# A change to a kernel

A Trainium2 kernel in raw Bass. Each change is traced through the code before it is run; then its result is given, and at the end why.

## The inputs

From the reference program:

~~~python
kernel_name = 'mk_adj_resnorm_d2_adj_r2_43e054'
_drawn_inputs = setup_inputs
def setup_inputs(seed: int=0):
    np.random.seed(seed)
    _w = jnp.asarray
    def _rec_inputs():
        import jax
        import jax.numpy as jnp
        _gk = jax.random.key(seed)
        x = -9.806e-05 + 1 * jax.random.normal(jax.random.fold_in(_gk, 1), (4096, 64), jnp.float32)
        _w = (1.0 + jnp.arange(4096, dtype=jnp.float32)) ** (-0.5)
        _w = _w / _w.mean()
        _pij = jnp.clip(0.00195312 * _w[:, None] * _w[None, :], 0.0, 1.0)
        _a = jax.random.uniform(jax.random.fold_in(_gk, 2), (4096, 4096)) < _pij
        adj = _a.astype(jnp.int32)
        return (x, adj)
    x, adj = _rec_inputs()
    def _L0_gnn_setup():
        import jax, jax.numpy as jnp
        import numpy as np
        ALPHA = 0.2
        NEG_BIG = -9000000000000000.0
        key = jax.random.key(seed)
        k1, k2, k3, k4, k5 = jax.random.split(key, 5)
        N, M, F_in, F_out = (4096, 4096, 64, 64)
        item_embs = jax.random.normal(k1, (N, F_in), dtype=jnp.float32)
        entity_embs = jax.random.normal(k2, (M, F_in), dtype=jnp.float32)
        adj = jax.random.randint(k3, (N, M), 0, 2, dtype=jnp.int32)
        W = jax.random.normal(k4, (F_in, F_out), dtype=jnp.float32)
        a = jax.random.normal(k5, (2 * F_out, 1), dtype=jnp.float32)
        return {'item_embs': item_embs, 'entity_embs': entity_embs, 'adj': adj, 'W': W, 'a': a}
    _L0_gnn_all = _L0_gnn_setup()
    _L0_gnn_in = {k: v for k, v in _L0_gnn_all.items() if k in ('entity_embs', 'W', 'a')}
    del _L0_gnn_all
    def _L1_gnn_setup():
        import jax, jax.numpy as jnp
        import numpy as np
        N = 4096
        F_IN = 64
        F_OUT = 64
        ALPHA = 0.2
        NEG_INF = -9000000000000000.0
        key = jax.random.key(seed)
        k1, k2, k3, k4 = jax.random.split(key, 4)
        h = jax.random.normal(k1, (N, F_IN), dtype=jnp.float32)
        adj = jax.random.randint(k2, (N, N), 0, 2, dtype=jnp.int32)
        W = jax.random.normal(k3, (F_OUT, F_IN), dtype=jnp.float32) * (1.0 / np.sqrt(F_IN))
        a = jax.random.normal(k4, (2 * F_OUT,), dtype=jnp.float32) * (1.0 / np.sqrt(2 * F_OUT))
        return {'h': h, 'adj': adj, 'W': W, 'a': a}
    _L1_gnn_all = _L1_gnn_setup()
    _L1_gnn_in = {k: v for k, v in _L1_gnn_all.items() if k in ('W', 'a')}
    del _L1_gnn_all
    return {'x': x, 'adj': adj, 'L0_gnn_entity_embs': _L0_gnn_in['entity_embs'], 'L0_gnn_W': _L0_gnn_in['W'], 'L0_gnn_a': _L0_gnn_in['a'], 'L1_gnn_W': _L1_gnn_in['W'], 'L1_gnn_a': _L1_gnn_in['a']}
def setup_inputs(seed=0):
    import zlib
    import numpy as np
    out = dict(_drawn_inputs(seed))
    spreads = {}
    factors = {}
    for name, (base, spread) in spreads.items():
        noise = np.random.default_rng([zlib.crc32(name.encode()), seed]).standard_normal(out[name].shape)
        drawn = base * np.exp(spread * noise) if base else spread * noise
        out[name] = jnp.asarray(drawn.astype(out[name].dtype))
    for name, factor in factors.items():
        out[name] = (out[name] * factor).astype(out[name].dtype)
    return out
~~~

## The kernel

This version passes the check below. Parts that the changes do not touch are left out, as marked.

~~~python
from contextlib import ExitStack
import concourse.bass as bass
from concourse import mybir
ALU = mybir.AluOpType
ACT = mybir.ActivationFunctionType
AX = mybir.AxisListType
F32 = mybir.dt.float32
BF16 = mybir.dt.bfloat16
I32 = mybir.dt.int32
U8 = mybir.dt.uint8
P = 128
SLOPE = 0.2
# ... lines 13 to 20 stand in the diff
    GW = GT * P
    C = -(-N // 3)
    CHUNKS = [(c, min(c + C, N)) for c in range(0, N, C)]
    BANK = 512
    VW = F + 1
    SIX = 6
    LEAD = 3 * GT
    TURN_AT = (6, 10, 14, 18, 22, 26)
    with ExitStack() as ctx:
        def sb(name, shape, dt):
            return ctx.enter_context(nc.sbuf_tensor(name, shape, dt))
        def sem(name):
            return ctx.enter_context(nc.semaphore(name))
        absent = sb("absent", [P, 2 * GT, N], BF16)
        edges = sb("edges", [P, 3, C], I32)
        d_row = sb("d_row", [P, N], F32)
        s_row = sb("s_row", [P, 2, GW], F32)
        probs = sb("probs", [P, 2, GW], F32)
        nodes = sb("nodes", [P, T, VW], F32)
        entities = sb("entities", [P, T, VW], F32)
# ... lines 41 to 44 left out
        u_rows = sb("u_rows", [P, GW], BF16)
        attended = sb("attended", [P, GT, VW], F32)
        tmp = sb("tmp", [P, 2, GT, F], F32)
        tmp_a, tmp_b = tmp[:, 0, :, :], tmp[:, 1, :, :]
        acc_sb = tmp[0:VW, :, :, :].rearrange("p a k f -> p (a k f)")
        ident = sb("ident", [P, P], F32)
        ident_b = sb("ident_b", [P, P], BF16)
        minus_big = sb("minus_big", [P, P], BF16)
        ones = sb("ones", [P, P], F32)
        pick = sb("pick", [P, P], BF16)
        value_sum = sb("value_sum", [P, VW], F32)
        d_col = sb("d_col", [P, 2, T], F32)
        nd8_col = sb("nd8_col", [P, 2, T], F32)
        s_col = sb("s_col", [P, 2, T], F32)
        s8_col = sb("s8_col", [P, 2, T], F32)
        low = sb("low", [P, 4, GT], F32)
        lowest = sb("lowest", [P, GT], F32)
        empty = sb("empty", [P, 2, GT], F32)
        guards = sb("guards", [P, 4, GT], F32)
        u_parts = sb("u_parts", [P, GT, 3], BF16)
        dens = sb("dens", [P, 2, GT], F32)
        stats = sb("stats", [P, 4, GT], F32)
# ... lines 67 to 88 stand in the diff
        consts_made = sem("consts_made")
        ones_made = sem("ones_made")
        reps_made = sem("reps_made")
        weights_done = sem("weights_done")
        weights_kept = sem("weights_kept")
        row_turner_made = sem("row_turner_made")
        turned_done = sem("turned_done")
        turned_kept = sem("turned_kept")
        node_done = sem("node_done")
        node_kept = sem("node_kept")
# ... lines 99 to 101 left out
        sum_kept = sem("sum_kept")
# ... lines 103 to 111 left out
        rows_kept = sem("rows_kept")
        filled = sem("filled")
        scored = sem("scored")
        exped = sem("exped")
        used = sem("used")
        acc_kept = sem("acc_kept")
        acc_turned = sem("acc_turned")
        attended_made = sem("attended_made")
        den_made = sem("den_made")
# ... lines 121 to 128 stand in the diff
        square_made = sem("square_made")
        finish_step = sem("finish_step")
        spread_var_made = sem("spread_var_made")
        last_scale_made = sem("last_scale_made")
        var_made = sem("var_made")
# ... lines 134 to 139 stand in the diff
            if c < 6:
                return misc[:, 1, :], misc[:, 0, 0:8]
            return work[0][:, (c - 6) * BANK:(c - 5) * BANK], acc[:, c - 6, 0:8]
        def by_tile(a):
            return a.rearrange("(t p) f -> p t f", p=P)
        @block.sync
        def _(sp):
            for to, frm in ((w0T_sb, w0T), (a_sb[:, 0, :], a0), (w1_sb, w1), (a_sb[:, 1, :], a1),
                            (w1T_sb, w1T)):
                sp.dma_start(to, frm).then_inc(weights_in, 16)
            sp.dma_start(eT_sb, eT).then_inc(columns_in, 16)
            def load_tile(layer, t, first):
                for c, (a, b) in enumerate(CHUNKS):
                    if not first:
                        sp.wait_ge(chunk_masked, 3 * T * layer + 3 * t + c - 2)
# ... lines 155 to 167 stand in the diff
            for g in range(G):
                sp.wait_ge(normed, G + g + 1)
                sp.dma_start(by_tile(out)[:, g * GT:(g + 1) * GT, :],
                             results[1][:, g * GT:(g + 1) * GT, 0:F]).then_inc(stored, 16)
            sp.wait_ge(stored, 16 * G)
        @block.gpsimd
        def _(pool):
            steps = [0]
            def mine(ins):
                steps[0] += 1
                ins.then_inc(pool_step, 1)
                pool.wait_ge(pool_step, steps[0])
            mine(pool.memset(ident[:, :], 0.0))
            mine(pool.affine_select(out=ident[:, :], in_=ident[:, :], compare_op=ALU.not_equal,
                                    fill=1.0, base=0, pattern=[[-1, P]], channel_multiplier=1))
# ... lines 183 to 204 stand in the diff
                                   ALU.mult).then_inc(cols_made, 1)
            def diagonal(layer, g):
                n = layer * G + g
                if n >= 2:
                    pool.wait_ge(scored, T * (n - 1))
                pool.tensor_tensor(
                    s_row[:, n % 2, :].rearrange("p (k q) -> p k q", k=GT),
                    ident[:, :].unsqueeze(1).to_broadcast([P, GT, P]),
                    s8_col[:, layer, g * GT:(g + 1) * GT].unsqueeze(2).to_broadcast([P, GT, P]),
# ... lines 214 to 219 stand in the diff
                to = results[layer][:, g * GT:(g + 1) * GT, 0:F]
                pool.wait_ge(attended_made, n + 1)
                pool.wait_ge(sum_kept, layer + 1)
                mine(pool.tensor_tensor(
                    tmp_a[:, :, :], value_sum[:, 0:F].unsqueeze(1).to_broadcast([P, GT, F]),
                    wide(empty[:, n % 2, :]), ALU.mult))
                mine(pool.tensor_tensor(tmp_b[:, :, :], attended[:, :, 0:F], tmp_a[:, :, :], ALU.add))
                pool.wait_ge(den_made, 2 * (n + 1))
                mine(pool.tensor_tensor(tmp_a[:, :, :], tmp_b[:, :, :], wide(dens[:, 1, :]), ALU.mult))
                h, other = tmp_a, tmp_b
                if layer == 0:
                    mine(pool.tensor_tensor(tmp_b[:, :, :], tmp_a[:, :, :], here, ALU.add))
                    h, other = tmp_b, tmp_a
                pool.tensor_scalar(other[:, :, :], h[:, :, :], 0.0, None, ALU.min).then_inc(neg_made, 1)
# ... lines 234 to 249 stand in the diff
                for g in range(G):
                    if g + 1 < G:
# ... lines 252 to 255 left out
                pool.tensor_tensor(stats[:, 1, :], stats[:, 3, :], half_neg[:, :],
                                   ALU.pow).then_inc(last_scale_made, 1)
        @block.scalar
        def _(act):
            def mask_chunk(layer, t, k, c):
                a, b = CHUNKS[c]
                act.wait_ge(chunk_in[c], 16 * T * layer + 16 * (t + 1))
                nc.scalar.activation(absent[:, k, a:b], edges[:, c, 0:b - a],
                                     ACT.Relu, bias=1.0, scale=-1.0).then_inc(chunk_masked, 1)
            def exp_step(layer, g, jt, slot, wait_used):
                n = layer * G + g
                act.wait_ge(scored, n * T + jt + 1)
                if wait_used:
                    act.wait_ge(used, n * T + jt - 1)
                nc.scalar.copy(values_now[:, slot, :], values[layer][:, bass.ds(jt, 1), :]
                               .rearrange("p a f -> p (a f)"))
                nc.scalar.activation(probs[:, slot, :], work[slot][:, :], ACT.Exp,
                                     bias=d_col[:, layer, bass.ds(jt, 1)]).then_inc(exped, 1)
            def keep_node1(c):
                tiles = slice(4 * c, 4 * c + 4)
# ... lines 276 to 284 stand in the diff
                               ).then_inc(spread_kept, 1)
            def keep_rows(n):
                act.wait_ge(rows_done, n + 1)
                at = 64 * (n % 2)
                nc.scalar.copy(u_rows[at:at + 3, :], misc[0:3, :, :].rearrange("p a b -> p (a b)")
                               ).then_inc(rows_kept, 1)
            def keep_sum(layer):
                act.wait_ge(sum_done, layer + 1)
                nc.scalar.copy(value_sum[:, :], acc[:, 1, 0:VW]).then_inc(sum_kept, 1)
            def keep_acc(n):
# ... lines 295 to 302 stand in the diff
                               misc[:, :, 0:4 * VW]).then_inc(attended_made, 1)
            def exp_neg(layer, g):
                n = layer * G + g
                act.wait_ge(neg_made, n + 1)
                it = tmp_a if layer == 0 else tmp_b
                nc.scalar.activation(it[:, :, :], it[:, :, :], ACT.Exp).then_inc(neg_exped, 1)
            def group(layer, g):
# ... lines 310 to 313 left out
                if incoming and nxt >= 2:
                    act.wait_ge(filled, T * (nxt - 1))
# ... lines 316 to 345 left out
                with act.Fori(2, GT // 2) as q:
                    six(q, {})
                with act.Fori(LEAD // 2, T // 2 - 1) as q:
                    for i in range(2):
                        exp_step(layer, g, q * 2 + i, i, True)
                exp_step(layer, g, T - 2, 0, True)
# ... lines 352 to 361 stand in the diff
                keep_sum(layer)
                keep_rows(layer * G)
# ... lines 364 to 366 left out
                keep_attended(layer * G + G - 1)
                exp_neg(layer, G - 1)
# ... lines 369 to 374 stand in the diff
            dve.memset(pick[:, :], 0.0).then_inc(ones_made, 1)
            dve.memset(u_rows[:, :], 0.0).then_inc(ones_made, 1)
            dve.wait_ge(ones_made, 3)
# ... lines 378 to 393 stand in the diff
            dve.memset(turner[F:VW, F:VW], 1.0).then_inc(row_turner_made, 1)
            dve.memset(entities[:, :, F:VW], 1.0).then_inc(ones_made, 1)
            dve.memset(nodes[:, :, F:VW], 1.0).then_inc(ones_made, 1)
            pieces = [0]
            def lowest_of_piece(n, k, piece, start, end, probs_free=False):
                dve.wait_ge(chunk_masked, 3 * (n * GT + k) + -(-end // C))
# ... lines 400 to 407 left out
            def lowest_of_group(count):
                for piece in range(1, count):
                    dve.wait_ge(row_low, pieces[0])
                    before = low[:, 0, :] if piece == 1 else lowest[:, :]
                    ins = dve.tensor_tensor(lowest[:, :], before, low[:, piece, :], ALU.min)
                    if piece < count - 1:
                        ins.then_inc(row_low, 1)
                        pieces[0] += 1
                ins.then_inc(lowest_made, 1)
            guard_steps = [0]
            def guard(layer, g):
                n = layer * G + g
                s = s_col[:, layer, g * GT:(g + 1) * GT]
                highest, m, u, rest = (guards[:, i, :] for i in range(4))
                def mine(ins):
                    guard_steps[0] += 1
                    ins.then_inc(guard_step, 1)
                    dve.wait_ge(guard_step, guard_steps[0])
                dve.wait_ge(lowest_made, n + 1)
                if n >= 1:
                    dve.wait_ge(rows_done, n)
                dve.tensor_scalar(empty[:, n % 2, :], lowest[:, :], 0.5, None,
                                  ALU.is_gt).then_inc(empty_made, 1)
                mine(dve.scalar_tensor_tensor(out=highest, in0=lowest[:, :], scalar=-1.0 / SHRINK,
                                              in1=s, op0=ALU.mult, op1=ALU.add))
                mine(dve.scalar_tensor_tensor(out=m, in0=highest, scalar=SLOPE, in1=highest,
                                              op0=ALU.mult, op1=ALU.max))
                dve.scalar_tensor_tensor(out=u_parts[:, :, 0], in0=s, scalar=SLOPE, in1=m,
                                         op0=ALU.mult, op1=ALU.subtract)
                mine(dve.scalar_tensor_tensor(out=u, in0=s, scalar=SLOPE, in1=m,
                                              op0=ALU.mult, op1=ALU.subtract))
                dve.tensor_tensor(u_parts[:, :, 1], u, u_parts[:, :, 0], ALU.subtract)
                mine(dve.tensor_tensor(rest, u, u_parts[:, :, 0], ALU.subtract))
                dve.tensor_tensor(u_parts[:, :, 2], rest, u_parts[:, :, 1],
                                  ALU.subtract).then_inc(parts_made, 1)
            def score_step(layer, g, jt):
                n = layer * G + g
                step = n * T + jt
                dve.wait_ge(filled, step + 1)
                dve.scalar_tensor_tensor(out=work[jt % 2][:, :], in0=s_row[:, n % 2, :],
                                         scalar=nd8_col[:, layer, jt:jt + 1], in1=work[jt % 2][:, :],
                                         op0=ALU.max, op1=ALU.add).then_inc(scored, 1)
            def denominator(layer, g):
                n = layer * G + g
                dve.wait_ge(attended_made, n + 1)
                dve.scalar_tensor_tensor(out=dens[:, 0, :], in0=empty[:, n % 2, :], scalar=float(N),
                                         in1=attended[:, :, F], op0=ALU.mult,
                                         op1=ALU.add).then_inc(den_made, 1)
                dve.wait_ge(den_made, 2 * n + 1)
                dve.reciprocal(dens[:, 1, :], dens[:, 0, :]).then_inc(den_made, 1)
# ... lines 458 to 468 stand in the diff
                dve.wait_ge(turned_done, c + 1)
                dve.tensor_copy(d_row[0:F, c * BANK:(c + 1) * BANK],
                                turned_place(c)).then_inc(turned_kept, 1)
            def spread_sum(layer):
                dve.wait_ge(sum_col_done, layer + 1)
                dve.tensor_scalar(sum_rep, ones[0:VW, :], acc[0:VW, 0, 0:1], None,
                                  ALU.mult).then_inc(sum_rep_made, 1)
            finish_steps = [0]
            def mine(ins):
                finish_steps[0] += 1
                ins.then_inc(finish_step, 1)
                dve.wait_ge(finish_step, finish_steps[0])
            def wide(column, width=F):
                return column.unsqueeze(2).to_broadcast([P, GT, width])
            def finish_last(layer):
                n = layer * G + G - 1
                here = nodes[:, (G - 1) * GT:T, 0:F]
                to = results[layer][:, (G - 1) * GT:T, 0:F]
# ... lines 487 to 494 left out
                h, other = tmp_a, tmp_b
                if layer == 0:
                    mine(dve.tensor_tensor(tmp_b[:, :, :], tmp_a[:, :, :], here, ALU.add))
                    h, other = tmp_b, tmp_a
                dve.tensor_scalar(other[:, :, :], h[:, :, :], 0.0, None, ALU.min).then_inc(neg_made, 1)
                mine(dve.scalar_tensor_tensor(out=h[:, :, :], in0=h[:, :, :], scalar=0.0, in1=here,
                                              op0=ALU.max, op1=ALU.add))
                dve.wait_ge(neg_exped, n + 1)
# ... lines 503 to 525 stand in the diff
                    for c in range(N // BANK):
                        dve.wait_ge(node_done, c + 1)
                        dve.tensor_scalar(d_row[:, c * BANK:(c + 1) * BANK],
                                          work[c // 2 % 2][:, c % 2 * BANK:(c % 2 + 1) * BANK],
                                          -SHRINK, None, ALU.mult).then_inc(node_kept, 1)
                    dve.wait_ge(node_kept, 8)
# ... lines 532 to 541 stand in the diff
                    n = layer * G + g
                    dve.wait_ge(spread_kept, n + 1)
                    for jt in range(T):
# ... lines 545 to 560 stand in the diff
                            if jt == T - 13:
                                dve.wait_ge(node_kept, 8 + 3)
                            if jt == T - 5:
                                dve.wait_ge(node_kept, 8 + 5)
                            if T - 13 <= jt:
                                piece, k = divmod(jt - (T - 13), GT)
                                lowest_of_piece(G, k, piece, CUTS[piece], CUTS[piece + 1])
                if layer == 0:
                    dve.wait_ge(node_kept, 8 + 6)
# ... lines 570 to 572 left out
                if layer == 0:
                    keep_turned(6)
                    keep_turned(7)
                    for k in range(GT):
                        lowest_of_piece(G, k, 2, CUTS[2], CUTS[3], True)
# ... lines 578 to 584 stand in the diff
        @block.tensor
# ... lines 586 to 599 stand in the diff
                for c in range(N // BANK):
                    if c >= 4:
                        pe.wait_ge(node_kept, c - 3)
# ... lines 603 to 608 stand in the diff
                    pe.wait_ge(consts_made, 1)
                if 0 < c < 7:
                    pe.wait_ge(node_kept, 8 + c)
                pe.wait_ge(attended_made, G - 1 if c < 6 else G)
                pe.wait_ge(lowest_made, G)
                for i in range(4):
                    last = pe.transpose(turned_place(c)[:, i * P:(i + 1) * P],
                                        nodes[:, 4 * c + i, 0:F], ident[:, :])
                last.then_inc(turned_done, 1)
# ... lines 618 to 637 stand in the diff
                          ident[0:VW, 0:VW] if layer == 0 else turner[:, :],
                          start=True, stop=True).then_inc(sum_done, 1)
            def spread(n):
                pe.wait_ge(diag_made, n + 1)
# ... lines 642 to 648 stand in the diff
                                     start=True, stop=True)
                last.then_inc(spread_done, 1)
            def rows(n):
                pe.wait_ge(parts_made, n + 1)
                pe.wait_ge(spread_kept, n + 1)
                for k in range(GT):
# ... lines 655 to 663 stand in the diff
                    pe.matmul(work[slot][:, cols], pick[mine, :], u_rows[mine, cols],
                              start=True, stop=False)
                    for k in range(4 * b, 4 * b + 4):
                        last = pe.matmul(work[slot][:, k * P:(k + 1) * P],
                                         absent[:, (n % 2) * GT + k, bass.ds(jt * P, P)],
                                         minus_big[:, :], start=False, stop=(k % 4 == 3))
                last.then_inc(filled, 1)
# ... lines 671 to 682 stand in the diff
                    if n < G:
                        last = pe.transpose(to, mine, ident[0:VW, 0:VW])
                    else:
                        last = pe.matmul(to, mine, turner[:, :], start=True, stop=True)
                last.then_inc(acc_turned, 1)
# ... lines 688 to 712 stand in the diff
                        tasks[12], tasks[T - 2] = (spread, n + 1), (rows, n + 1)
                    if n == G - 1:
                        for c, at in enumerate(TURN_AT):
                            tasks[at], tasks[at + 2] = (turn_nodes, c), (node1, c)
                    done = 4
                    for at in sorted({*tasks, T}):
                        if at > done:
                            steps(n, done, at)
                        if at in tasks:
                            task, what = tasks[at]
                            task(what)
                        done = at
                for jt in range(T - 2, T):
                    use(layer * G + G - 1, jt, jt % 2, False)
                turn_acc(layer * G + G - 1)
                if layer == 0:
                    for c in (6, 7):
# ... lines 730 to 735 stand in the diff
    from concourse import mybir as _mybir
    from concourse.bass_utils import run_bass_kernel_spmd as _run
    nc = _bacc.Bacc("TRN2", target_bir_lowering=False, num_devices=1)
# ... lines 739 to 746 stand in the diff
    arrays, args = {}, []
    for name, a in given.items():
        a = _np.ascontiguousarray(a)
        arrays[f"in_{name}_dram"] = a
        args.append(nc.dram_tensor(f"in_{name}_dram", a.shape, _mybir.dt.from_np(a.dtype),
                                   kind="ExternalInput").ap())
    out = nc.dram_tensor("out_dram", x.shape, _mybir.dt.from_np(x.dtype), kind="ExternalOutput").ap()
    two_attention_layers(nc, *args, out)
    return _run(nc, [arrays], core_ids=[0]).results[0]["out_dram"]
~~~

## The check

Each version is built for the chip and then run in the instruction-level simulator with its race detector on. The run must end, and the outputs must be finite and agree with the reference within bounds. A version can fail by a data race, a semaphore race, a deadlock, NaN or inf, wrong values, a read of memory that it has not written, or a refusal by the build. The simulator fills memory that was never written with NaN and refuses most reads of bytes that still belong to an earlier tile.

## Change 1, to the kernel above

~~~diff
--- before.py
+++ after.py
@@ -13,8 +13,8 @@
 EPS = 1e-5
 SHRINK = 2.0 ** -40
 BIG = 2.0 ** 60
-def two_attention_layers(nc, x, adj, e, eT, w0T, a0, w1, w1T, a1, out):
-    N, F = x.shape
+def two_attention_layers(nc, adj, eT, xT, w0T, a0, w1, w1T, a1, out):
+    F, N = xT.shape
     T = N // P
     GT = 8
     G = T // GT
@@ -67,22 +67,20 @@
         half_neg = sb("half_neg", [P, GT], F32)
         w0T_sb, w1_sb, w1T_sb = tmp_b[0:F, 0, :], tmp_b[0:F, 1, :], tmp_b[0:F, 3, :]
         a_sb = tmp_b[0:F, 2, 0:4].rearrange("f (l c) -> f l c", l=2)
-        a_rep = tmp_a[0:F, 0:6, :].rearrange("f (l h) c -> f l (h c)", l=3)
+        a_rep = tmp_a[0:F, 0:4, :].rearrange("f (l h) c -> f l (h c)", l=2)
         sum_rep = tmp_a[0:VW, 0:2, :].rearrange("f a b -> f (a b)")
         w_rep = [tmp_b[0:F, 4:6, :].rearrange("f a b -> f (a b)"),
                  sb("w_rep", [F, P], F32)[:, :]]
         w_cols = sb("w_cols", [F, 2], F32)
-        w_row = sb("w_row", [P, 2, F], F32)
+        w_wide = sb("w_wide", [F, 2, VW], F32)
         turner = sb("turner", [VW, VW], F32)
         work = [ctx.enter_context(nc.psum_tensor(f"work{i}", [P, GW], F32)) for i in range(2)]
         acc = ctx.enter_context(nc.psum_tensor("acc", [P, 2, BANK], F32))
         misc = ctx.enter_context(nc.psum_tensor("misc", [P, 2, BANK], F32))
         eT_sb = absent[0:F, GT:GT + 2, :].rearrange("p a b -> p (a b)").bitcast(F32)
-        weighed = probs[:, 1, :].rearrange("p (s k f) -> p s k f", s=2, k=GT)
+        xT_sb = absent[0:F, GT + 2:GT + 4, :].rearrange("p a b -> p (a b)").bitcast(F32)
         spare = probs[:, 0, :].bitcast(U8).rearrange("p (s c) -> p s c", s=2)
         weights_in = sem("weights_in")
-        entities_in = sem("entities_in")
-        nodes_in = sem("nodes_in")
         columns_in = sem("columns_in")
         chunk_in = [sem(f"chunk_in{i}") for i in range(3)]
         chunk_masked = sem("chunk_masked")
@@ -121,8 +119,8 @@
         neg_made = sem("neg_made")
         neg_exped = sem("neg_exped")
         y_made = sem("y_made")
-        weighed_made = sem("weighed_made")
-        col_sums = sem("col_sums")
+        tiles_done = sem("tiles_done")
+        tiles_kept = sem("tiles_kept")
         empty_made = sem("empty_made")
         guard_step = sem("guard_step")
         mean_made = sem("mean_made")
@@ -134,6 +132,8 @@
         normed = sem("normed")
         stored = sem("stored")
         block = ctx.enter_context(nc.Block())
+        def tiles_place(i):
+            return (acc, misc)[i // 2 % 2][:, i % 2, 0:4 * VW].rearrange("p (t f) -> p t f", t=4)
         def turned_place(c):
             return misc[0:F, 0 if c < 6 else c - 6, :]
         def node1_places(c):
@@ -155,13 +155,8 @@
                     sp.dma_start(edges[:, c, 0:b - a], adj[bass.ds(t * P, P), a:b]
                                  ).then_inc(chunk_in[c], 16)
             load_tile(0, 0, True)
-            with sp.Fori(1, 4) as t:
-                load_tile(0, t, False)
-            sp.dma_start(nodes[:, :, 0:F], by_tile(x)).then_inc(nodes_in, 16)
-            with sp.Fori(4, 6) as t:
-                load_tile(0, t, False)
-            sp.dma_start(entities[:, :, 0:F], by_tile(e)).then_inc(entities_in, 16)
-            with sp.Fori(6, T) as t:
+            sp.dma_start(xT_sb, xT).then_inc(columns_in, 16)
+            with sp.Fori(1, T) as t:
                 load_tile(0, t, False)
             with sp.Fori(0, T) as t:
                 load_tile(1, t, False)
@@ -183,22 +178,11 @@
             mine(pool.tensor_copy(ident_b[:, :], ident[:, :]))
             mine(pool.tensor_scalar(minus_big[:, :], ident[:, :], -BIG, None, ALU.mult))
             pool.memset(half_neg[:, :], -0.5).then_inc(consts_made, 1)
-            def weigh():
-                pool.wait_ge(weights_kept, 1)
-                for i in range(2 * G):
-                    which, rows = (1, nodes) if i < G else (0, entities)
-                    pool.wait_ge(nodes_in if i < G else entities_in, 16)
-                    if i >= 2:
-                        pool.wait_ge(col_sums, i - 1)
-                    pool.tensor_tensor(
-                        weighed[:, i % 2, :, :], rows[:, i % G * GT:(i % G + 1) * GT, 0:F],
-                        w_row[:, which, :].unsqueeze(1).to_broadcast([P, GT, F]),
-                        ALU.mult).then_inc(weighed_made, 1)
             def columns(layer):
                 if layer == 0:
-                    pool.wait_ge(col_sums, 2 * G)
+                    pool.wait_ge(tiles_kept, 16)
                 else:
-                    pool.wait_ge(node_kept, 16)
+                    pool.wait_ge(node_kept, 8 + 9)
                 mine(pool.tensor_scalar(s8_col[:, layer, :], s_col[:, layer, :], 1 - SLOPE, None,
                                         ALU.mult))
                 pool.tensor_scalar(nd8_col[:, layer, :], d_col[:, layer, :], -(1 - SLOPE), None,
@@ -214,6 +198,13 @@
                     ALU.mult).then_inc(diag_made, 1)
             def wide(column):
                 return column.unsqueeze(2).to_broadcast([P, GT, F])
+            def row_sums(rows, stat):
+                width = F // 2
+                while width > 1:
+                    mine(pool.tensor_tensor(tmp_a[:, :, 0:width], rows[:, :, 0:width],
+                                            rows[:, :, width:2 * width], ALU.add))
+                    rows, width = tmp_a, width // 2
+                mine(pool.tensor_tensor(stats[:, stat, :], rows[:, :, 0], rows[:, :, 1], ALU.add))
             def finish(layer, g):
                 n = layer * G + g
                 here = nodes[:, g * GT:(g + 1) * GT, 0:F]
@@ -234,16 +225,15 @@
                 mine(pool.tensor_scalar(h[:, :, :], h[:, :, :], 0.0, -1.0, ALU.max, ALU.add))
                 pool.wait_ge(neg_exped, n + 1)
                 mine(pool.tensor_tensor(h[:, :, :], h[:, :, :], other[:, :, :], ALU.add))
-                pool.tensor_tensor(to, here, h[:, :, :], ALU.add).then_inc(y_made, 1)
-                pool.wait_ge(mean_made, n + 1)
+                mine(pool.tensor_tensor(to, here, h[:, :, :], ALU.add))
+                row_sums(to, 0)
                 mine(pool.tensor_scalar(stats[:, 1, :], stats[:, 0, :], 1.0 / F, None, ALU.mult))
                 mine(pool.tensor_tensor(to, to, wide(stats[:, 1, :]), ALU.subtract))
-                pool.tensor_tensor(tmp_a[:, :, :], to, to, ALU.mult).then_inc(square_made, 1)
-                pool.wait_ge(var_made, n + 1)
+                mine(pool.tensor_tensor(tmp_b[:, :, :], to, to, ALU.mult))
+                row_sums(tmp_b, 2)
                 mine(pool.tensor_scalar(stats[:, 3, :], stats[:, 2, :], 1.0 / F, EPS, ALU.mult, ALU.add))
                 mine(pool.tensor_tensor(stats[:, 1, :], stats[:, 3, :], half_neg[:, :], ALU.pow))
                 pool.tensor_tensor(to, to, wide(stats[:, 1, :]), ALU.mult).then_inc(normed, 1)
-            weigh()
             for layer in range(2):
                 columns(layer)
                 diagonal(layer, 0)
@@ -276,9 +266,20 @@
                 act.wait_ge(node_done, 8 + c + 1)
                 d_all, got = node1_places(c)
                 got = got.rearrange("p (t c) -> p t c", t=4)
-                nc.scalar.mul(d_row[:, c * BANK:(c + 1) * BANK], d_all, -SHRINK)
+                ins = nc.scalar.mul(d_row[:, c * BANK:(c + 1) * BANK], d_all, -SHRINK)
+                if c >= 6:
+                    ins.then_inc(node_kept, 1)
+                    return
                 nc.scalar.copy(d_col[:, 1, tiles], got[:, :, 0])
                 nc.scalar.copy(s_col[:, 1, tiles], got[:, :, 1]).then_inc(node_kept, 1)
+            def keep_last_cols():
+                act.wait_ge(node_done, 8 + 9)
+                for c in (6, 7):
+                    tiles = slice(4 * c, 4 * c + 4)
+                    got = node1_places(c)[1].rearrange("p (t c) -> p t c", t=4)
+                    nc.scalar.copy(d_col[:, 1, tiles], got[:, :, 0])
+                    last = nc.scalar.copy(s_col[:, 1, tiles], got[:, :, 1])
+                last.then_inc(node_kept, 1)
             def keep_spread(n):
                 act.wait_ge(spread_done, n + 1)
                 nc.scalar.copy(s_row[:, n % 2, :], misc[:, :, :].rearrange("p a b -> p (a b)")
@@ -295,8 +296,9 @@
                 act.wait_ge(used, T * (n + 1))
                 if n > 0:
                     act.wait_ge(normed, n)
-                nc.scalar.copy(acc_sb, acc[0:VW, :, :].rearrange("p a b -> p (a b)")
-                               ).then_inc(acc_kept, 1)
+                for b in range(2):
+                    nc.scalar.copy(acc_sb[:, b * BANK:(b + 1) * BANK],
+                                   acc[0:VW, b, :]).then_inc(acc_kept, 1)
             def keep_attended(n):
                 act.wait_ge(acc_turned, n + 1)
                 nc.scalar.copy(attended[:, :, :].rearrange("p (a k) f -> p a (k f)", a=2),
@@ -352,10 +354,23 @@
                 if g + 1 < G:
                     keep_rows(n + 1)
                 exp_step(layer, g, T - 1, 1, True)
-            with act.Fori(0, GT) as k:
+            def keep_tiles(i):
+                tiles = slice(i % 8 * 4, i % 8 * 4 + 4)
+                to, col = ((entities, d_col), (nodes, s_col))[i // 8]
+                act.wait_ge(tiles_done, i + 1)
+                nc.scalar.copy(to[:, tiles, 0:F], tiles_place(i)[:, :, 0:F])
+                nc.scalar.copy(col[:, 0, tiles], tiles_place(i)[:, :, F]).then_inc(tiles_kept, 1)
+            def mask_tile(k):
                 for c in range(3):
                     mask_chunk(0, k, k, c)
-            act.wait_ge(entities_in, 16)
+            mask_tile(0)
+            with act.Fori(1, 3) as k:
+                mask_tile(k)
+            for k in range(3, 7):
+                mask_tile(k)
+                for i in range(4 * k - 12, 4 * k - 8):
+                    keep_tiles(i)
+            mask_tile(7)
             act.wait_ge(ones_made, 7)
             for layer in range(2):
                 keep_spread(layer * G)
@@ -369,6 +384,7 @@
                 if layer == 0:
                     keep_node1(6)
                     keep_node1(7)
+                    keep_last_cols()
         @block.vector
         def _(dve):
             dve.memset(ones[:, :], 1.0).then_inc(ones_made, 1)
@@ -378,16 +394,20 @@
             dve.memset(pick[0:3, :], 1.0).then_inc(ones_made, 1)
             dve.memset(pick[64:67, :], 1.0).then_inc(ones_made, 1)
             dve.wait_ge(weights_in, 16 * 5)
-            for i, (layer, c) in enumerate(((0, 1), (1, 1), (0, 0))):
-                dve.tensor_scalar(a_rep[:, i, :], ones[0:F, :], a_sb[:, layer, c:c + 1], None,
+            for layer in range(2):
+                dve.tensor_scalar(a_rep[:, layer, :], ones[0:F, :], a_sb[:, layer, 1:2], None,
                                   ALU.mult).then_inc(reps_made, 1)
+            dve.wait_ge(consts_made, 1)
+            for i in range(2):
+                dve.tensor_copy(w_wide[:, i, 0:F], ident[0:F, 0:F])
             dve.wait_ge(weights_done, 1)
             for layer in range(2):
                 dve.tensor_copy(w_rep[layer], misc[0:F, 0, layer * P:(layer + 1) * P])
             dve.tensor_copy(w_cols[:, 0:1], misc[0:F, 0, P:P + 1])
-            dve.tensor_copy(w_cols[:, 1:2], misc[0:F, 0, 2 * P:2 * P + 1])
-            dve.tensor_copy(w_row[:, :, :].rearrange("p a f -> p (a f)"),
-                            misc[:, 1, 0:2 * F]).then_inc(weights_kept, 1)
+            dve.tensor_copy(w_cols[:, 1:2], misc[0:F, 0, 2 * P + 1:2 * P + 2])
+            dve.tensor_copy(w_wide[:, 0, F:VW], misc[0:F, 0, 0:1])
+            dve.tensor_copy(w_wide[:, 1, F:VW],
+                            misc[0:F, 0, 2 * P:2 * P + 1]).then_inc(weights_kept, 1)
             dve.tensor_copy(turner[0:F, 0:F], w1T_sb).then_inc(row_turner_made, 1)
             dve.memset(turner[0:F, F:VW], 0.0).then_inc(row_turner_made, 1)
             dve.memset(turner[F:VW, 0:F], 0.0).then_inc(row_turner_made, 1)
@@ -458,11 +478,11 @@
             def row_sums(layer, g, second):
                 n = layer * G + g
                 if not second:
-                    dve.wait_ge(y_made, n + 1)
+                    dve.wait_ge(y_made, layer + 1)
                     dve.tensor_reduce(stats[:, 0, :], results[layer][:, g * GT:(g + 1) * GT, 0:F], AX.X,
                                       ALU.add).then_inc(mean_made, 1)
                 else:
-                    dve.wait_ge(square_made, n + 1)
+                    dve.wait_ge(square_made, layer + 1)
                     dve.tensor_reduce(stats[:, 2, :], tmp_a[:, :, :], AX.X,
                                       ALU.add).then_inc(var_made, 1)
             def keep_turned(c):
@@ -503,23 +523,16 @@
                 dve.scalar_tensor_tensor(out=to, in0=other[:, :, :], scalar=-1.0, in1=h[:, :, :],
                                          op0=ALU.add, op1=ALU.add).then_inc(y_made, 1)
                 row_sums(layer, G - 1, False)
-                dve.wait_ge(mean_made, n + 1)
+                dve.wait_ge(mean_made, layer + 1)
                 mine(dve.tensor_scalar(stats[:, 1, :], stats[:, 0, :], 1.0 / F, None, ALU.mult))
                 mine(dve.tensor_tensor(to, to, wide(stats[:, 1, :]), ALU.subtract))
                 dve.tensor_tensor(tmp_a[:, :, :], to, to, ALU.mult).then_inc(square_made, 1)
                 row_sums(layer, G - 1, True)
-                dve.wait_ge(var_made, n + 1)
+                dve.wait_ge(var_made, layer + 1)
                 dve.tensor_scalar(stats[:, 3, :], stats[:, 2, :], 1.0 / F, EPS, ALU.mult,
                                   ALU.add).then_inc(spread_var_made, 1)
                 dve.wait_ge(last_scale_made, layer + 1)
                 dve.tensor_tensor(to, to, wide(stats[:, 1, :]), ALU.mult).then_inc(normed, 1)
-            def sum_columns(of_entities):
-                for c in range(G):
-                    i = of_entities * G + c
-                    to = d_col if of_entities else s_col
-                    dve.wait_ge(weighed_made, i + 1)
-                    dve.tensor_reduce(to[:, 0, c * GT:(c + 1) * GT], weighed[:, i % 2, :, :],
-                                      AX.X, ALU.add).then_inc(col_sums, 1)
             CUTS = [0, C, 5 * BANK, 6 * BANK, N]
             for layer in range(2):
                 if layer == 0:
@@ -532,10 +545,10 @@
                     for k in range(GT):
                         for c, (a, b) in enumerate(CHUNKS):
                             lowest_of_piece(0, k, c, a, b, True)
-                        if k in (4, 6):
-                            sum_columns(k == 6)
-                    spread_sum(0)
+                        if k == 6:
+                            spread_sum(0)
                     lowest_of_group(3)
+                    dve.wait_ge(tiles_kept, 16)
                     guard(0, 0)
                 dve.wait_ge(cols_made, layer + 1)
                 for g in range(G):
@@ -545,16 +558,13 @@
                         score_step(layer, g, jt)
                         if g > 0 and jt == 6:
                             denominator(layer, g - 1)
-                        if g > 0 and jt == 12:
-                            row_sums(layer, g - 1, False)
-                        if g > 0 and jt == 15:
-                            row_sums(layer, g - 1, True)
                         if g + 1 < G and 2 <= jt < 2 + LEAD:
                             k, c = divmod(jt - 2, 3)
                             lowest_of_piece(n + 1, k, c, *CHUNKS[c])
-                            if jt == 1 + LEAD:
-                                lowest_of_group(3)
-                                guard(layer, g + 1)
+                        if g + 1 < G and jt == 2 + LEAD:
+                            lowest_of_group(3)
+                        if g + 1 < G and jt == 3 + LEAD:
+                            guard(layer, g + 1)
                         if n == G - 1:
                             if jt in TURN_AT:
                                 keep_turned(TURN_AT.index(jt))
@@ -578,7 +588,7 @@
                     dve.wait_ge(node_kept, 8 + 8)
                     for k in range(GT):
                         lowest_of_piece(G, k, 3, CUTS[3], CUTS[4], True)
-                        if k == 6:
+                        if k == 4:
                             spread_sum(1)
                     lowest_of_group(4)
                     guard(1, 0)
@@ -586,14 +596,14 @@
         def _(pe):
             pe.wait_ge(ones_made, 5)
             pe.wait_ge(weights_in, 16 * 5)
-            pe.wait_ge(reps_made, 3)
+            pe.wait_ge(reps_made, 2)
             for layer, w in ((0, w0T_sb), (1, w1_sb)):
                 pe.matmul(misc[0:F, 0, layer * P:(layer + 1) * P], w, a_rep[:, layer, :],
                           start=True, stop=True)
-            pe.matmul(misc[0:F, 0, 2 * P:2 * P + 1], w1_sb, a_sb[:, 1, 0:1], start=True, stop=True)
-            pe.matmul(misc[:, 1, 0:F], a_rep[:, 0, :], w0T_sb, start=True, stop=True)
-            pe.matmul(misc[:, 1, F:2 * F], a_rep[:, 2, :], w0T_sb,
-                      start=True, stop=True).then_inc(weights_done, 1)
+            for layer, w in ((0, w0T_sb), (1, w1_sb)):
+                last = pe.matmul(misc[0:F, 0, 2 * P + layer:2 * P + layer + 1], w,
+                                 a_sb[:, layer, 0:1], start=True, stop=True)
+            last.then_inc(weights_done, 1)
             pe.wait_ge(weights_kept, 1)
             pe.wait_ge(columns_in, 16)
             def entity_rows():
@@ -603,6 +613,17 @@
                     pe.matmul(work[c // 2 % 2][:, c % 2 * BANK:(c % 2 + 1) * BANK], w_rep[0],
                               eT_sb[:, c * BANK:(c + 1) * BANK],
                               start=True, stop=True).then_inc(node_done, 1)
+            def tiles():
+                pe.wait_ge(columns_in, 32)
+                for i in range(16):
+                    if i >= 4:
+                        pe.wait_ge(tiles_kept, i - 3)
+                    for t in range(4):
+                        at = (i % 8 * 4 + t) * P
+                        last = pe.matmul(tiles_place(i)[:, t, :],
+                                         (eT_sb, xT_sb)[i // 8][:, at:at + P],
+                                         w_wide[:, i // 8, :], start=True, stop=True)
+                    last.then_inc(tiles_done, 1)
             def turn_nodes(c):
                 pe.wait_ge(normed, c // 2 + 1)
                 if c == 0:
@@ -618,20 +639,29 @@
             def node1(c):
                 pe.wait_ge(turned_kept, c + 1)
                 d_all, got = node1_places(c)
-                pe.matmul(d_all, w_rep[1], d_row[0:F, c * BANK:(c + 1) * BANK],
-                          start=True, stop=True)
+                last = pe.matmul(d_all, w_rep[1], d_row[0:F, c * BANK:(c + 1) * BANK],
+                                 start=True, stop=True)
+                if c < 6:
+                    last = node1_cols(c)
+                last.then_inc(node_done, 1)
+            def node1_cols(c):
+                got = node1_places(c)[1]
                 for i in range(4):
                     t = 4 * c + i
                     last = pe.matmul(got[:, 2 * i:2 * i + 2], d_row[0:F, t * P:(t + 1) * P],
                                      w_cols[:, :], start=True, stop=True)
-                last.then_inc(node_done, 1)
+                return last
             def sum_values(layer):
-                pe.wait_ge(entities_in, 16)
+                if layer == 0:
+                    pe.wait_ge(tiles_kept, 16)
+                else:
+                    pe.wait_ge(node_kept, 8 + 9)
                 pe.wait_ge(ones_made, 7)
                 for t in range(T):
                     last = pe.matmul(acc[0:VW, 0, 0:1], values[layer][:, t, :], ones[:, 0:1],
                                      start=(t == 0), stop=(t == T - 1))
                 last.then_inc(sum_col_done, 1)
+            def spread_values(layer):
                 pe.wait_ge(sum_rep_made, layer + 1)
                 pe.wait_ge(row_turner_made, 4)
                 pe.matmul(acc[:, 1, 0:VW], sum_rep,
@@ -642,7 +672,7 @@
                 if n % G >= 2:
                     pe.wait_ge(attended_made, n - 1)
                 if n == G:
-                    pe.wait_ge(node_kept, 16)
+                    pe.wait_ge(node_kept, 8 + 9)
                 for b in range(2):
                     last = pe.matmul(misc[:, b, :], ones[:, :],
                                      s_row[:, n % 2, b * BANK:(b + 1) * BANK],
@@ -655,9 +685,20 @@
                     last = pe.matmul(misc[0:3, k // 4, (k % 4) * P:(k % 4 + 1) * P],
                                      u_parts[:, k, :], ident_b[:, :], start=True, stop=True)
                 last.then_inc(rows_done, 1)
-            def fill(n, jt, slot, fresh):
-                if not fresh:
-                    pe.wait_ge(exped, n * T + jt - 1)
+            def fill_masks_first(n, slot):
+                for k in range(GT):
+                    pe.matmul(work[slot][:, k * P:(k + 1) * P],
+                              absent[:, (n % 2) * GT + k, slot * P:(slot + 1) * P],
+                              minus_big[:, :], start=True, stop=False, skip_group_check=True)
+            def fill_rows_last(n, slot):
+                mine = slice(64 * (n % 2), 64 * (n % 2) + 64)
+                for b in range(2):
+                    cols = slice(b * BANK, (b + 1) * BANK)
+                    last = pe.matmul(work[slot][:, cols], pick[mine, :], u_rows[mine, cols],
+                                     start=False, stop=True, skip_group_check=True)
+                last.then_inc(filled, 1)
+            def fill(n, jt, slot):
+                pe.wait_ge(exped, n * T + jt - 1)
                 mine = slice(64 * (n % 2), 64 * (n % 2) + 64)
                 for b in range(2):
                     cols = slice(b * BANK, (b + 1) * BANK)
@@ -671,12 +712,14 @@
             def use(n, jt, slot, first):
                 pe.wait_ge(exped, n * T + jt + 1)
                 for b in range(2):
+                    if first and n > 0:
+                        pe.wait_ge(acc_kept, 2 * n - 1 + b)
                     last = pe.matmul(acc[0:VW, b, :], values_now[:, slot, :],
                                      probs[:, slot, b * BANK:(b + 1) * BANK],
                                      start=first, stop=False, skip_group_check=True)
                 last.then_inc(used, 1)
             def turn_acc(n):
-                pe.wait_ge(acc_kept, n + 1)
+                pe.wait_ge(acc_kept, 2 * (n + 1))
                 for k in range(GT):
                     to = misc[:, k // 4, (k % 4) * VW:(k % 4 + 1) * VW]
                     mine = acc_sb[:, k * P:(k + 1) * P]
@@ -688,25 +731,37 @@
             def steps(n, a, b):
                 with pe.Fori(a // 2, b // 2) as q:
                     for i in range(2):
-                        fill(n, q * 2 + i, i, False)
+                        fill(n, q * 2 + i, i)
                         use(n, q * 2 + i - 2, i, False)
             entity_rows()
+            tiles()
             for layer in range(2):
-                spread(layer * G)
-                sum_values(layer)
-                rows(layer * G)
-                pe.wait_ge(sum_kept, layer + 1)
+                if layer == 0:
+                    sum_values(layer)
+                    spread_values(layer)
+                    spread(0)
+                else:
+                    sum_values(layer)
+                    spread(G)
+                    spread_values(layer)
                 for g in range(G):
                     n = layer * G + g
-                    pe.wait_ge(rows_kept, n + 1)
-                    for jt in range(2):
-                        fill(n, jt, jt, n == 0)
-                        if g > 0:
+                    if g == 0:
+                        pe.wait_ge(exped, T * n) if n else None
+                        fill_masks_first(n, 0)
+                        fill_masks_first(n, 1)
+                        rows(n)
+                        pe.wait_ge(rows_kept, n + 1)
+                        fill_rows_last(n, 0)
+                        fill_rows_last(n, 1)
+                        pe.wait_ge(sum_kept, layer + 1)
+                    else:
+                        pe.wait_ge(rows_kept, n + 1)
+                        for jt in range(2):
+                            fill(n, jt, jt)
                             use(n - 1, T - 2 + jt, jt, False)
-                    if g > 0:
-                        pe.wait_ge(acc_kept, n)
                     for jt in range(2, 4):
-                        fill(n, jt, jt % 2, False)
+                        fill(n, jt, jt % 2)
                         use(n, jt - 2, jt % 2, jt == 2)
                     tasks = {4: (turn_acc, n - 1)} if g > 0 else {}
                     if g + 1 < G:
@@ -730,6 +785,8 @@
                         turn_nodes(c)
                     for c in (6, 7):
                         node1(c)
+                    node1_cols(6)
+                    node1_cols(7).then_inc(node_done, 1)
 def kernel(x, adj, L0_gnn_entity_embs, L0_gnn_W, L0_gnn_a, L1_gnn_W, L1_gnn_a):
     import numpy as _np
     import concourse.bacc as _bacc
@@ -739,8 +796,8 @@
     x, e = _np.asarray(x), _np.asarray(L0_gnn_entity_embs)
     w0, w1 = _np.asarray(L0_gnn_W), _np.asarray(L1_gnn_W)
     given = {
-        "x": x, "adj": _np.asarray(adj), "e": e,
-        "eT": e.T,
+        "adj": _np.asarray(adj),
+        "eT": e.T, "xT": x.T,
         "w0T": w0.T, "a0": _np.asarray(L0_gnn_a).reshape(2, -1).T,
         "w1": w1, "w1T": w1.T, "a1": _np.asarray(L1_gnn_a).reshape(2, -1).T,
     }
~~~

### Trace

1. Hunks in order.
 - Signature: `x` and `e` go; `xT` comes in.
 - Buffers: `a_rep` has two slots, `w_row` becomes `w_wide`, `xT_sb` overlays `absent` slots 10 and 11, and `weighed` goes.
 - Semaphores: `entities_in`, `nodes_in`, `weighed_made`, `col_sums` go; `tiles_done`, `tiles_kept` arrive.
 - `tiles_place` uses `acc` and `misc` banks.
 - SP: loads `xT_sb` after tile 0, then tiles 1..31.
 - Pool: `weigh` goes; `columns` waits on `tiles_kept` 16 or `node_kept` 17; `row_sums` moves to Pool.
 - ACT: `keep_node1` for c 6 and 7 is split, `keep_last_cols` is added, `acc_kept` rises twice per group, `keep_tiles` is interleaved with `mask_tile`.
 - DVE: weight copies, renumbered stat waits, moved `spread_sum`, guard one step later.
 - PE: `tiles`, `node1_cols`, split `spread_values`, `fill_masks_first` and `fill_rows_last` on `work`, and per-bank waits in `use`.

2. Weights. `reps_made` now reaches 2 and PE waits for 2. The products go to columns 0:128, 128:256, 256 and 257 of `misc` bank 0. `w_cols` takes column 0 of layer 1 (P) and column 257; `w_wide` takes column 0 for the entity d part and column 256 for the node s part. `ident` is read by DVE after `consts_made` 1, so its bytes exist. This closes.

3. `tiles`. `tiles_place(0)` is `acc` bank 0, 1 is `acc` bank 1, 2 and 3 are `misc`; i = 4 reuses `acc` bank 0 after `tiles_kept` 1. Each holds 4*65 = 260 floats, inside 512. i = 15 waits for 12. `columns_in` 32 requires both loads, and `xT_sb` has 4096 floats in two bf16 rows of 4096, that is 16384 bytes. ACT copies columns 0:64 and column 64. The `misc` weight columns were read before `weights_kept` 1. Do layer-0 masks overwrite the transposed inputs? Tiles 0..7 use slots 0..7, and the inputs sit in 8..11; ACT writes slots 8 upward only inside `group`, after `tiles_kept` 16. Closed.

4. `acc_kept`. After group n it is 2n+2, and `use` with `first` in group n waits for 2n-1 for bank 0 and 2n for bank 1. For n = 1 that is 1 and 2, matching `keep_acc(0)`. `turn_acc(n)` waits for 2n+2. Closed.

5. Node counts. Layer 0 gives `node_kept` 8, then six in `keep_node1` 0..5 (14), one each for 6 and 7 (16), and one from `keep_last_cols` (17). `node_done` gets 8, then 8, then the ninth from `node1_cols(7)`. The waits for 8+9 fit, and DVE's wait for 8+8 precedes reads of `d_row` and, in `guard(1, 0)`, of `s_col` tiles 0 to 7. Closed.

6. Stats. Pool performs groups 0..2 alone; DVE increments `y_made`, `square_made` and `mean_made` once per layer, so `layer + 1` matches. The halving add from width 32 to 2 writes `tmp_a[...,0:width]`, from width 16 on over equal input addresses, each step followed by `pool_step`. After width 2 the loop leaves width 1 and adds columns 0 and 1. Closed.

7. New use of `absent` by PE. `fill_masks_first(0, slot)` reads `absent[:, (n % 2) * GT + k, slot * P:(slot + 1) * P]` for k = 0..7. Who orders the writes of k = 7? ACT writes them in `mask_tile(7)`, incrementing `chunk_masked` to 22, 23, 24, and that call stands after the `keep_tiles` loop whose last increment makes `tiles_kept` 16.

8. From `entity_rows` on, the PE waits before it, in order: `node_kept` up to 4, `columns_in` 32, `tiles_kept` up to 12, then in `sum_values(0)` `tiles_kept` 16 and `ones_made` 7, in `spread_values` `sum_rep_made` 1 and `row_turner_made` 4, in `spread` `diag_made` 1. For n = 0 the line `pe.wait_ge(exped, T * n) if n else None` waits for nothing. `tiles_kept` 16 is raised before `mask_tile(7)` is issued, so it does not cover that tile.

9. Could `sum_rep_made` carry it? DVE calls `spread_sum(0)` under `if k == 6`, after `lowest_of_piece(0, 6, 2, ...)`, whose wait is 3*6 + 3 = 21. Tile 7 is 22 to 24, so DVE has not waited for it. `diag_made` 1 comes from Pool after `columns(0)`, which waits only for `tiles_kept` 16, and then `diagonal(0, 0)`. Neither passes through tile 7. `rows(0)` waits on `parts_made` 1, which does follow all of `lowest_of_piece(0, 7, ...)`, and on `spread_kept` 1, which follows `mask_tile(7)` on ACT; but `rows(n)` is called after both `fill_masks_first` calls. So the PE read of `absent[:, 7, 0:256]` and ACT's write of chunk (0, 1366) have no ordering path. The earlier form filled only after `rows_kept`, which closed this.

10. The `work` banks at that point: `sum_rep_made` follows DVE's `node_kept` 8 wait, so the entity rows were read. No conflict there. For layer 1, `node_kept` 17 from ACT follows all layer-0 groups, covering masks of n = G, and `exped` 128 is joined by DVE's `sum_rep_made` 2 for the scored reads.

11. Written bits in the new fill. Four matmuls with `start=True` target one bank. The Trainium skill's PSUM page says such a matmul clears the bits over the whole 2 KiB bank in the quadrants written, keeping the data. After k = 3 only columns 384:512 have set bits; `fill_rows_last` with `start=False` adds there and overwrites 0:384. The masks of k = 0, 1, 2 (and 4, 5, 6) vanish for jt 0 and 1. With layer-0 scores of deviation about 64, an absent key can exceed the guarded maximum by more than 88, so exp may also overflow.

12. Ranking. The unordered read of tile 7 is reached first, at the mask matmuls of group 0, and exists on every schedule, since no path orders it. The lost masks take effect later, giving wrong or infinite scores. The forecast is a data race on `absent` slot 7, with the lost masks as the fallback failure.

Verdict before the run: it fails with a data race (chance of passing: 3 in 100).

### Result

The version failed with a semaphore race.

~~~text
SemaphoreRace: PE (I-4483) waits for semaphore $101 columns_in >= 16, which can be met by SP (I-57) (incremented it to 16) and also by SP (I-61) (incremented it to 32): on hardware the wait may pass after either.
~~~

## Trying a fix

PE waits for `columns_in` >= 16 before `entity_rows`. The `eT_sb` load raises it to 16 and the new `xT_sb` load to 32. Nothing makes SP hold the second load until that wait has passed, so its increments can help meet the count before all of `eT_sb` has landed. The added `xT_sb` load set this off. A separate semaphore lets both loads stay in flight; `tiles` then waits for it at 16.

Three later faults need mending too. Steps 9 and 11 hold: PE needs `chunk_masked` 24 before the first masks, and only one `start=True` per bank. Also, `node_done` for c 6 and 7 now precedes `node1_cols`, so `keep_node1` overwrites `d_row` columns that PE still has to read. The patch puts those products before the increment.

~~~diff
--- before.py
+++ after.py
@@ -83,4 +83,5 @@
         weights_in = sem("weights_in")
         columns_in = sem("columns_in")
+        nodes_in = sem("nodes_in")
         chunk_in = [sem(f"chunk_in{i}") for i in range(3)]
         chunk_masked = sem("chunk_masked")
@@ -156,5 +157,5 @@
                                  ).then_inc(chunk_in[c], 16)
             load_tile(0, 0, True)
-            sp.dma_start(xT_sb, xT).then_inc(columns_in, 16)
+            sp.dma_start(xT_sb, xT).then_inc(nodes_in, 16)
             with sp.Fori(1, T) as t:
                 load_tile(0, t, False)
@@ -274,5 +275,5 @@
                 nc.scalar.copy(s_col[:, 1, tiles], got[:, :, 1]).then_inc(node_kept, 1)
             def keep_last_cols():
-                act.wait_ge(node_done, 8 + 9)
+                act.wait_ge(node_done, 8 + 8)
                 for c in (6, 7):
                     tiles = slice(4 * c, 4 * c + 4)
@@ -615,5 +616,5 @@
                               start=True, stop=True).then_inc(node_done, 1)
             def tiles():
-                pe.wait_ge(columns_in, 32)
+                pe.wait_ge(nodes_in, 16)
                 for i in range(16):
                     if i >= 4:
@@ -642,6 +643,5 @@
                 last = pe.matmul(d_all, w_rep[1], d_row[0:F, c * BANK:(c + 1) * BANK],
                                  start=True, stop=True)
-                if c < 6:
-                    last = node1_cols(c)
+                last = node1_cols(c)
                 last.then_inc(node_done, 1)
             def node1_cols(c):
@@ -690,5 +690,6 @@
                     pe.matmul(work[slot][:, k * P:(k + 1) * P],
                               absent[:, (n % 2) * GT + k, slot * P:(slot + 1) * P],
-                              minus_big[:, :], start=True, stop=False, skip_group_check=True)
+                              minus_big[:, :], start=(k % 4 == 0), stop=False,
+                              skip_group_check=True)
             def fill_rows_last(n, slot):
                 mine = slice(64 * (n % 2), 64 * (n % 2) + 64)
@@ -749,4 +750,5 @@
                     if g == 0:
                         pe.wait_ge(exped, T * n) if n else None
+                        pe.wait_ge(chunk_masked, 3 * GT * (n + 1))
                         fill_masks_first(n, 0)
                         fill_masks_first(n, 1)
@@ -786,6 +788,4 @@
                     for c in (6, 7):
                         node1(c)
-                    node1_cols(6)
-                    node1_cols(7).then_inc(node_done, 1)
 def kernel(x, adj, L0_gnn_entity_embs, L0_gnn_W, L0_gnn_a, L1_gnn_W, L1_gnn_a):
     import numpy as _np
~~~

Each column load has its own count. PE reads masks only after 24 chunks in layer 0 and 120 in layer 1, both reached before ACT needs PE's fill. The first mask of a bank clears its bits; the other three overwrite and the rows add. `node_done` ends at 16 and `node_kept` still at 17. The main risk is `empty`: DVE no longer waits for Pool's `y_made` and `square_made`, and the order may rest on left-out ACT lines. Chance of passing: 73 in 100.

The patched version passed the check.

The pass confirms that one semaphore per load removes the reported race. The patched version was not run on a chip, and the other hunks were not tested alone. The patch cures the fault but gives up part of the change: the column products of c 6 and 7 again precede `node_done`. "PE needs `chunk_masked` 24" is too strong: the first masks read `slot * P:(slot + 1) * P`, inside chunk 0, so 22 would do. The forecast's worry about `empty` was a guess at left-out ACT lines.

## Why change 1 failed

The deciding rule comes from the message, and the Trainium skill's DMA page supports it: up to 16 engines each post +1, so two DMAs in flight on one semaphore can fill a count before the first has landed. For example, eight engines that finished both loads give 16 while the other eight still owe parts of `eT_sb`. A chip could give wrong values this way, though no run here shows it. Before the change `columns_in` had one load, so 16 could mean only that load.

The trace in hindsight. Step 3 stopped short: "`columns_in` 32 requires both loads" is true but checks only the second wait. Step 8 lists `columns_in` 32 and omits the 16 that PE meets earlier. It was assumed that the unchanged wait kept its meaning. Step 12's "reached first" is wrong too, since this wait precedes `tiles()`. Step 1 miscounts the move of `guard`: it goes from `jt == 1 + LEAD` to `jt == 3 + LEAD`, two steps later; this has no part in the failure.

Step 5 closed too early. `node1(6)` raised `node_done` to 15, letting ACT's `keep_node1(6)` overwrite its `d_row` columns while PE's later `node1_cols(6)` still read them: a race by the code, which the failing run did not report.

Apart from the waits that step 8 omits, steps 7 to 9 and step 11 hold by the code and the PSUM page, though the failing run did not report them. The patched version has none of these faults: it waits for `3 * GT * (n + 1)` masked chunks, clears each bank's bits once with `start=(k % 4 == 0)`, and raises `node_done` after the column products. The overflow in step 11 was not run.

To carry over. When a change adds a second DMA to an existing semaphore, recheck every older wait on it: unless the second DMA is issued only after that wait has passed, or after the first DMA's full count has arrived, a count of 16 no longer shows that the first transfer landed.
